# A change to a kernel

A Trainium2 kernel in raw Bass. Each change is traced through the code before it is run; then its result is given, and at the end why.

## The inputs

From the reference program:

~~~python
kernel_name = 'mk_adj_preln_d4_adj_r2_848ea0'
~~~

The reference program's inputs, by name, type and shape:

~~~text
x: float32 [64, 128, 384]
adj: float32 [64, 128, 128]
L0_gnn_Wq: float32 [384, 384]
L0_gnn_bq: float32 [384]
L0_gnn_Wk: float32 [384, 384]
L0_gnn_bk: float32 [384]
L0_gnn_Wv: float32 [384, 384]
L0_gnn_bv: float32 [384]
L0_gnn_beta: float32 []
L1_gnn_W_left: float32 [384, 384]
L1_gnn_b_left: float32 [384]
L1_gnn_W_self: float32 [384, 384]
L1_gnn_b_self: float32 [384]
L1_gnn_W_right: float32 [384, 384]
L1_gnn_b_right: float32 [384]
L1_gnn_gamma: float32 [384]
L1_gnn_beta: float32 [384]
L2_gnn_Wl: float32 [2, 384, 384]
L2_gnn_bl: float32 [2, 384]
L2_gnn_Ws: float32 [2, 384, 384]
L2_gnn_bs: float32 [2, 384]
L2_gnn_Wr: float32 [2, 384, 384]
L2_gnn_br: float32 [2, 384]
L2_gnn_ln_w: float32 [2, 384]
L2_gnn_ln_b: float32 [2, 384]
L3_gnn_Wq: float32 [384, 384]
L3_gnn_Wk: float32 [384, 384]
L3_gnn_Wv: float32 [384, 384]
L3_gnn_bv: float32 [384]
L3_gnn_Wo: float32 [384, 384]
L3_gnn_bo: float32 [384]
~~~

## The kernel

This version passes the check below. Parts that the changes do not touch are left out, as marked.

~~~python
from contextlib import ExitStack
import numpy as np
import concourse.bass as bass
from concourse import mybir
F32 = mybir.dt.float32
F16 = mybir.dt.float16
I32 = mybir.dt.int32
ALU = mybir.AluOpType
ACT = mybir.ActivationFunctionType
AX = mybir.AxisListType
G = 64
P = 128
D = 384
C = D // P
H = 12
HD = D // H
HC = P // HD
VW = HD + 2
EPS_PRE = 1e-5
# ... lines 20 to 25 stand in the diff
    return slice(c * P, (c + 1) * P)
class Turn:
    def __init__(self, eng, phase, t, values=None):
        self.eng, self.phase, self.t, self.values = eng, phase, t, values
# ... lines 30 to 38 left out
    def done(self, k=0, each=1, base=None):
        base = self.phase.base if base is None else base
        return self._value(self._affine(self.t, each, each * (k + 1 + base)))
    def graph(self, k=0):
        return self._value(self.phase.graph_of(self._affine(self.t, 1, k)))
    def graph_done(self, k=0, base=0):
        return self._value(self._affine(self.phase.graph_of(self._affine(self.t, 1, k)), 1, 1 + base))
    def kind(self, k=0):
        return self.phase.kind_of(self._affine(self.t, 1, k))
    def has(self, k):
        return not isinstance(self.t, int) or 0 <= self.t + k < self.phase.tasks
    def slot(self, k=0):
        return (self.t + k) % 2 if isinstance(self.t, int) else (self.t[1] + k) % 2
class Phase:
    tasks = G
    def __init__(self, base=0, first=2, after=0):
        self.base, self.first, self.after = base, first, after
# ... lines 56 to 59 left out
    def run(self, eng, step):
# ... lines 61 to 66 left out
        for t in range(self.tasks - 2, self.tasks + self.after):
            step(Turn(eng, self, t))
class TwoLayerPhase(Phase):
    tasks = 2 * G
    def kind_of(self, t):
        if isinstance(t, int):
            return "first" if t == 0 or (t % 2 and t < self.tasks - 1) else "second"
        return "first" if t[1] % 2 else "second"
# ... lines 75 to 81 stand in the diff
            step(Turn(eng, self, t))
        with eng.Fori(2, G - 1) as i:
# ... lines 84 to 90 stand in the diff
        return
    eng.wait_ge(sem, value)
def three_products(pe, out, stat, move, first=True, last=True):
    pe.matmul(out, stat[0], move[0], start=first, stop=False)
    pe.matmul(out, stat[0], move[1], start=False, stop=False)
    return pe.matmul(out, stat[1], move[0], start=False, stop=last)
def build(nc, ins, out):
    with ExitStack() as ctx:
        def sb(stack, name, shape, dt=F32):
            return stack.enter_context(nc.sbuf_tensor(name, shape, dt))
# ... lines 101 to 108 left out
        raw_bias = sb(ctx, "raw_bias", [P, 10, D])
        ident = sb(ctx, "identity", [P, P])
        beside = sb(ctx, "right_of_left_of_diagonal", [P, 2, P])
        minus_half = sb(ctx, "minus_half", [P, 1])
        ones16 = sb(ctx, "ones16", [P, P], F16)
        adj_tile = sb(ctx, "adj_tile", [P, 2, P])
# ... lines 115 to 118 left out
        scale = sb(ctx, "weight_scale", [P, 4])
        unscale = sb(ctx, "weight_unscale", [P, 4])
# ... lines 121 to 124 left out
        def wait_apart(eng, *awaited):
            eng.wait_ge(tables_ready, 1)
            for semaphore, value in awaited:
                wait(eng, semaphore, value)
        def load_weights(sp, matrices, biases):
            for k, name in enumerate(matrices):
                src = name if not isinstance(name, str) else ins[name]
                sp.dma_start(raw[:, k], src.rearrange("(c p) n -> p c n", p=P)).then_inc(weights_loaded, 16)
            for k, name in enumerate(biases):
                src = name if not isinstance(name, str) else ins[name]
                if len(src.shape) == 0 or src.shape[-1] == 1:
                    sp.dma_start(raw_bias[:, k, 0:1], src.partition_broadcast(P)).then_inc(weights_loaded, 16)
# ... lines 137 to 143 stand in the diff
            n_prepared, n_turned, n_split = prepared["phases"], prepared["turned"], prepared["split"]
            prepared["phases"] += 1
            group_of = {k: g for g, (ms, _) in enumerate(groups) for k in ms}
            work = [(k, c) for k in sorted(group_of) for c in range(C)]
# ... lines 148 to 151 left out
            with nc.Block() as block:
                if load:
                    @block.sync
                    def _(sp):
                        load_weights(sp, *load)
                @block.gpsimd
                def _(pool):
                    if tables:
                        made = sem("tables_made")
                        pool.memset(ident[:, :], 0.0).then_inc(made, 1)
# ... lines 162 to 169 left out
                        pool.affine_select(out=beside[:, 1, :], in_=beside[:, 1, :], compare_op=ALU.is_gt, fill=0.0,
                                           base=0, pattern=[[1, P]], channel_multiplier=-1).then_inc(tables_ready, 1)
# ... lines 172 to 174 left out
                def _(dve):
                    def link(ins_):
                        prepared["chain"] += 1
                        ins_.then_inc(dve_chain, 1)
                        dve.wait_ge(dve_chain, prepared["chain"])
                    link(dve.memset(amax[:, :, :], 0.0))
                    dve.wait_ge(weights_loaded, weights_asked[0] if not load else 16 * (len(load[0]) + len(load[1])))
                    last = None
                    for g, (ms, bs) in enumerate(groups):
                        for n, k in enumerate(ms):
                            last = dve.tensor_reduce(amax[:, g, n:n + 1], raw[:, k], AX.XY, ALU.max,
                                                     apply_absolute_value=True)
                        for n, k in enumerate(bs):
                            last = dve.tensor_reduce(amax[:, g, len(ms) + n:len(ms) + n + 1], raw_bias[:, k], AX.X,
# ... lines 189 to 192 left out
                    link(dve.tensor_scalar(pow2[:, :].bitcast(I32), gall[:, :].bitcast(I32), EXPONENT, None,
                                           ALU.bitwise_and))
                    link(dve.tensor_scalar(pow2[:, :], pow2[:, :], 2.0 ** -60, None, ALU.max))
                    link(dve.reciprocal(scale[:, :], pow2[:, :]))
# ... lines 197 to 206 stand in the diff
                        g = group_of[k]
                        dve.scalar_tensor_tensor(out=w_lo[:, k, c], in0=src, scalar=scale[:, g:g + 1],
                                                 in1=w_hi[:, k, c], op0=ALU.mult, op1=ALU.subtract).then_inc(lo_ready, 1)
                    if extra:
                        extra(dve, link)
                @block.scalar
                def _(act):
                    act.wait_ge(scaled, n_prepared + 1)
                    for n, (k, c) in enumerate(work):
# ... lines 216 to 219 left out
                        act.activation(w_hi[:, k, c], src, ACT.Copy, scale=scale[:, g:g + 1]).then_inc(hi_ready, 1)
                if transposed:
                    @block.tensor
                    def _(pe):
# ... lines 224 to 231 left out
        def attention(tag, w_hi, w_lo, last_layer, next_load, bias_rows=None, v_bias=None, minus_beta=None, out_bias=None):
            with ExitStack() as s:
                h = sb(s, f"{tag}_h", [P, D])
                hT = [sb(s, f"{tag}_hT_{a}", [P, 2, D], F16) for a in ("hi", "lo")]
                qT = [sb(s, f"{tag}_qT_{a}", [P, D], F16) for a in ("hi", "lo")]
                kT = [sb(s, f"{tag}_kT_{a}", [P, D], F16) for a in ("hi", "lo")]
                v = [sb(s, f"{tag}_v_{a}", [P, 2, H, VW], F16) for a in ("hi", "lo")]
# ... lines 239 to 242 left out
                pT = [sb(s, f"{tag}_pT_{a}", [P, H, P], F16) for a in ("hi", "lo")]
# ... lines 244 to 254 left out
                    oT = [sb(s, f"{tag}_oT_{a}", [P, D], F16) for a in ("hi", "lo")]
# ... lines 256 to 295 left out
                with nc.Block() as block:
# ... lines 297 to 307 left out
                            sp.dma_start(adj_tile[:, n_.slot(k), :], ins["adj"][n_.graph(k)]).then_inc(adj_loaded, 16)
# ... lines 309 to 338 left out
                        def add_to_x(n_, k):
                            wait(pool, attended_ready, n_.done(k))
                            wait(pool, x_done, n_.done(k - 1))
                            pool.tensor_tensor(xsum[:, :], attended[:, :], v_bias[:, :], ALU.add).then_inc(xsum_ready, 1)
                            wait_apart(pool, (xsum_ready, n_.done(k)))
                            g = n_.graph(k)
                            pool.tensor_tensor(x[:, g, :], x[:, g, :], xsum[:, :], ALU.add).then_inc(x_done, 1)
# ... lines 346 to 377 left out
                        def turned_hi(n_, k):
                            wait(act, v_psum, n_.done(k - 2))
                            wait(act, hT_psum, n_.done(k))
                            act.activation(hT[0][:, n_.slot(k), :], hT_bank[:, 0:D], ACT.Copy).then_inc(hT_hi, 1)
# ... lines 382 to 441 left out
                        def stats(n_, k):
                            if not last_layer:
                                wait_apart(dve, (x_loaded, n_.done(k, 16)))
                            dve.bn_stats(bn[:, :], x[:, n_.graph(k), :]).then_inc(stats_done, 1)
                        def mean_var(n_, k):
                            wait_apart(dve, (stats_done, n_.done(k)))
                            dve.bn_aggr(mv[:, :], bn[:, :]).then_inc(mean_ready, 1)
                        def var_eps(n_, k):
                            wait(dve, ln_ready, n_.done(k - 1))
                            wait(dve, mean_ready, n_.done(k))
                            dve.tensor_scalar(ve[:, 0:1], mv[:, 1:2], EPS_PRE, None, ALU.add)
                            dve.tensor_scalar(ve[:, 1:2], mv[:, 0:1], -1.0, None, ALU.mult).then_inc(var_ready, 1)
# ... lines 454 to 466 left out
                        def turned_lo(n_, k):
                            wait(dve, hT_hi, n_.done(k))
                            dve.tensor_tensor(hT[1][:, n_.slot(k), :], hT_bank[:, 0:D], hT[0][:, n_.slot(k), :],
                                              ALU.subtract).then_inc(hT_lo, 1)
# ... lines 471 to 592 left out
                    def _(pe):
                        pe.wait_ge(tables_ready, 1)
                        pe.wait_ge(setup, setups)
                        def turn_h(n_, k):
                            wait(pe, hT_lo, n_.done(k - 1))
                            if last_layer:
                                wait(pe, result_ready, n_.done(k - 4, base=0))
                            wait(pe, h_ready, n_.done(k))
                            for c in range(C):
                                mm = pe.transpose(hT_bank[:, c128(c)], h[:, c128(c)], ident[:, :])
                            mm.then_inc(hT_psum, 1)
# ... lines 604 to 613 left out
                        def project_v(n_, k):
                            wait(pe, v_lo, n_.done(k - 1))
                            if last_layer:
                                wait(pe, oT_lo, n_.done(k - 2, base=0))
# ... lines 618 to 621 left out
                        def score(n_):
# ... lines 623 to 629 left out
                            mm.then_inc(s_psum, 1)
# ... lines 631 to 651 left out
                        def project_out(n_, k):
                            wait(pe, oT_lo, n_.done(k, base=0))
# ... lines 654 to 659 left out
                        def step(n_):
# ... lines 661 to 675 left out
                            if n_.has(0):
                                wait(pe, max_ready[C - 1], n_.done())
# ... lines 678 to 687 left out
                                wait(pe, attended_ready, n_.done(-2))
                                attend(n_, -1)
                        phase.run(pe, step)
# ... lines 691 to 711 stand in the diff
                sides = sb(s, f"{tag}_sides", [P, 2, P])
                sidesv = [sb(s, f"{tag}_sides_{a}", [P, 2, P], F16) for a in ("hi", "lo")]
                cx = sb(s, f"{tag}_ctx", [P, D])
                o = sb(s, f"{tag}_o", [P, D])
                og = sb(s, f"{tag}_og", [P, D])
                ob = sb(s, f"{tag}_ob", [P, D])
                bn = sb(s, f"{tag}_bn", [P, 6])
                mv = sb(s, f"{tag}_mean_var", [P, 2])
                ve = sb(s, f"{tag}_var_eps", [P, 2])
# ... lines 721 to 738 stand in the diff
                group = {"only": 0, "first": 0, "second": 1}
                def hTs(n_, k, c):
                    return hT[0][:, n_.slot(k), c128(c)], hT[1][:, n_.slot(k), c128(c)]
                with nc.Block() as block:
                    @block.sync
# ... lines 744 to 752 stand in the diff
                        pool.wait_ge(tables_ready, 1)
                        def norm(n_, k):
                            wait(pool, d["var_ready"], n_.graph_done(k, graph_base))
                            wait(pool, d["h_ready"], n_.graph_done(k, graph_base - 1))
                            pool.tensor_tensor(ln[:, 0:1], ve[:, 0:1], minus_half[:, :], ALU.pow).then_inc(d["rstd_ready"], 1)
                            wait(pool, d["rstd_ready"], n_.graph_done(k, graph_base))
# ... lines 759 to 780 stand in the diff
                                if n_.kind(k - 1) == "first":
# ... lines 782 to 808 stand in the diff
                        act.wait_ge(tables_ready, 1)
                        def normed(n_, k):
                            wait_apart(act, (d["ln_ready"], n_.graph_done(k, graph_base)), (d["hT_psum"], n_.done(k - 1)))
                            act.activation(h[:, :], x[:, n_.graph(k), :], ACT.Relu, bias=ln[:, 1:2],
                                           scale=ln[:, 0:1]).then_inc(d["h_ready"], 1)
                        def turned_hi(n_, k):
# ... lines 815 to 827 stand in the diff
                            act.activation(o[:, :], cx[:, :], ACT.Identity, bias=cln[:, 1:2],
                                           scale=cln[:, 0:1]).then_inc(d["o_ready"], 1)
                        def second_input(n_, k):
                            wait(act, d["tail_ready"], n_.done(k))
                            wait(act, d["hT_psum"], n_.done(k + 1))
                            act.activation(h2[:, :], ob[:, :], ACT.Relu).then_inc(d["h2_ready"], 1)
                        def step(n_):
                            if isinstance(n_.t, int) and n_.t == 0:
# ... lines 836 to 862 stand in the diff
                            dve.tensor_scalar(ve[:, 1:2], mv[:, 0:1], -1.0, None, ALU.mult).then_inc(d["var_ready"], 1)
                        def turned_lo(n_, k):
                            wait(dve, d["hT_hi"], n_.done(k))
                            dve.tensor_tensor(hT[1][:, n_.slot(k), :], hT_bank[:, 0:D], hT[0][:, n_.slot(k), :],
                                              ALU.subtract).then_inc(d["hT_lo"], 1)
                        def row_max(n_):
                            wait(dve, d["u_psum"], n_.done())
                            dve.tensor_reduce(nraw[:, :], u_bank[:, 0:P], AX.X, ALU.max, negate=True).then_inc(d["rmax_ready"], 1)
                            wait(dve, d["rmax_ready"], n_.done())
                            dve.tensor_scalar(nmax[:, :], nraw[:, :], scalev, None, ALU.mult).then_inc(d["nmax_ready"], 1)
                        def mask(n_):
                            wait(dve, d["adj_loaded"], n_.done(0, 16))
# ... lines 875 to 945 stand in the diff
                        def turn_h(n_, k):
                            if n_.kind(k) == "second":
                                wait(pe, d["h2_ready"], n_.graph_done(k))
                                src = h2
                            else:
                                wait(pe, d["h_ready"], n_.graph_done(k, graph_base))
# ... lines 952 to 955 left out
                        def similarity(n_):
                            wait(pe, d["hT_lo"], n_.done())
                            for c in range(C):
                                mm = three_products(pe, u_bank[:, 0:P], hTs(n_, 0, c), hTs(n_, 0, c),
                                                    first=c == 0, last=c == C - 1)
# ... lines 961 to 991 stand in the diff
              ["L1_gnn_b_left", "L1_gnn_b_self", "L1_gnn_b_right", "L1_gnn_gamma", "L1_gnn_beta"])
        L2 = ([ins[f"L2_gnn_W{w}"][n] for n in (0, 1) for w in "lsr"],
              [ins[f"L2_gnn_{b}"][n] for n in (0, 1) for b in ("bl", "bs", "br", "ln_w", "ln_b")])
        L3 = (["L3_gnn_Wq", "L3_gnn_Wk", "L3_gnn_Wv", "L3_gnn_Wo"], ["L3_gnn_bv", "L3_gnn_bo"])
# ... lines 996 to 1037 stand in the diff
            bvT = sb(s, "L3_bvT", [P, C, P])
            bvT16 = [sb(s, f"L3_bvT_{a}", [P, C, P], F16) for a in ("hi", "lo")]
            prepare("W3", w_hi, w_lo, [([0], []), ([1], []), ([2], []), ([3], [])], True)
            turned, split, summed = sem("bv_turned"), sem("bv_split"), sem("bv_summed")
            with nc.Block() as block:
                @block.tensor
                def _(pe):
# ... lines 1045 to 1053 left out
                def _(dve):
# ... lines 1055 to 1058 left out
                    dve.tensor_tensor(bvT16[1][:, :, :], turned_bv, bvT16[0][:, :, :], ALU.subtract).then_inc(split, 1)
# ... lines 1060 to 1082 left out
~~~

## The check

Each version is built for the chip and then run in the instruction-level simulator with its race detector on. The run must end, and the outputs must be finite and agree with the reference within bounds. A version can fail by a data race, a semaphore race, a deadlock, NaN or inf, wrong values, a read of memory that it has not written, or a refusal by the build. The simulator fills memory that was never written with NaN and refuses most reads of bytes that still belong to an earlier tile.

## Change 1, to the kernel above

~~~diff
--- before.py
+++ after.py
@@ -20,6 +20,7 @@
 EPS_LN = 1e-12
 MASKED = -9e15
 LOWEST = -3.4e38
+SMALLEST = 1e-37
 EXPONENT = 0x7F800000
 TOP = 8.0
 def c128(c):
@@ -75,7 +76,6 @@
     def graph_of(self, t):
         if isinstance(t, int):
             return t // 2 + t % 2 if self.kind_of(t) == "first" else (t - 1) // 2 if t % 2 else t // 2 - 1
-        assert t[0] == 2
         return (1, (t[1] + 1) // 2) if t[1] % 2 else (1, t[1] // 2 - 1)
     def run(self, eng, step):
         for t in (0, 1, 2):
@@ -84,7 +84,7 @@
             values = {"i": i}
             step(Turn(eng, self, (2, -1), values))
             step(Turn(eng, self, (2, 0), values))
-        for t in (self.tasks - 3, self.tasks - 2, self.tasks - 1):
+        for t in range(self.tasks - 3, self.tasks + self.after):
             step(Turn(eng, self, t))
 def wait(eng, sem, value):
     if isinstance(value, int) and value <= 0:
@@ -137,7 +137,15 @@
                 else:
                     sp.dma_start(raw_bias[:, k], src.partition_broadcast(P)).then_inc(weights_loaded, 16)
             weights_asked[0] += 16 * (len(matrices) + len(biases))
-        def prepare(tag, w_hi, w_lo, groups, transposed, scaled_biases=(), extra=None, load=None, tables=False):
+        def split_bias_rows(dve, link, rows, high, low, biases):
+            dve.memset(rows[:, :, :], 0.0)
+            for n, (k, g) in enumerate(biases):
+                link(dve.tensor_scalar(high[:, :], raw_bias[:, k], scale[:, g:g + 1], None, ALU.mult))
+                link(dve.scalar_tensor_tensor(out=low[:, :], in0=raw_bias[:, k], scalar=scale[:, g:g + 1],
+                                              in1=high[:, :], op0=ALU.mult, op1=ALU.subtract))
+                dve.tensor_copy(rows[0:1, n, :], high[0:1, :])
+                dve.tensor_copy(rows[32:33, n, :], low[32:33, :])
+        def prepare(tag, w_hi, w_lo, groups, transposed, extra=None, load=None, tables=False):
             reduced, scaled, dve_chain = sem("w_amax"), sem("w_scaled"), sem("w_chain")
             all_max = sem("w_all_max")
             turned, hi_ready, lo_ready = sem("w_turned"), sem("w_hi"), sem("w_lo")
@@ -197,10 +205,6 @@
                     dve.tensor_scalar(scale[:, :], scale[:, :], TOP, None, ALU.mult)
                     dve.tensor_scalar(unscale[:, :], pow2[:, :], 1.0 / TOP, None, ALU.mult).then_inc(scaled, 1)
                     dve.wait_ge(scaled, n_prepared + 1)
-                    for k, g, dst in scaled_biases:
-                        last = dve.tensor_scalar(dst, raw_bias[:, k], scale[:, g:g + 1], None, ALU.mult)
-                    if scaled_biases:
-                        link(last)
                     for n, (k, c) in enumerate(work):
                         dve.wait_ge(hi_ready, n_split + n + 1)
                         src = banks[n % 6][:, 0:D] if transposed else raw[:, k, c]
@@ -691,21 +695,19 @@
         d = {}
         for name in ("adj_loaded", "stats_done", "mean_ready", "var_ready", "rstd_ready", "ln_ready", "h_ready", "h2_ready",
                      "hT_psum", "hT_hi", "hT_lo", "u_psum", "rmax_ready", "nmax_ready", "p_ready", "e_ready", "diag_ready",
-                     "den_ready", "recip_ready", "row_ready", "row2_ready",
-                     "l_psum", "l_sum", "l_hi", "l_lo", "r_psum", "r_sum", "r_hi", "r_lo", "s_psum", "s_sum",
+                     "den_ready", "scaled_den_ready", "eps_ready",
+                     "l_psum", "l_hi", "l_lo", "r_psum", "r_hi", "r_lo", "s_psum", "own_ready",
                      "eT_psum", "a_sum", "a_hi", "a_lo", "c_psum", "ctx_ready", "cstats_done", "cmean_ready", "cvar_ready",
-                     "crstd_ready", "cscale_ready", "cln_ready", "o_ready", "gained", "tail_ready", "x_done"):
+                     "crstd_ready", "cln_ready", "o_ready", "gained", "tail_ready", "x_done"):
             d[name] = None
-        def directed(tag, phase, graph_base, w_hi, w_lo, tables, next_load):
+        def directed(tag, phase, graph_base, w_hi, w_lo, bias_rows, tables, next_load):
             with ExitStack() as s:
                 h = sb(s, f"{tag}_h", [P, D])
                 h2 = sb(s, f"{tag}_h2", [P, D])
                 hT = [sb(s, f"{tag}_hT_{a}", [P, 2, D], F16) for a in ("hi", "lo")]
-                left = sb(s, f"{tag}_left", [P, D])
-                right = sb(s, f"{tag}_right", [P, D])
-                own = sb(s, f"{tag}_own", [P, D])
                 leftv = [sb(s, f"{tag}_left_{a}", [P, D], F16) for a in ("hi", "lo")]
                 rightv = [sb(s, f"{tag}_right_{a}", [P, D], F16) for a in ("hi", "lo")]
+                own = sb(s, f"{tag}_own_weighted", [P, D])
                 e = sb(s, f"{tag}_e", [P, P])
                 em = sb(s, f"{tag}_e_masked", [P, P])
                 junk = sb(s, f"{tag}_junk", [P, P])
@@ -721,18 +723,16 @@
                 ln = sb(s, f"{tag}_ln_scale_bias", [P, 2])
                 cbn = sb(s, f"{tag}_cbn", [P, 6])
                 cmv = sb(s, f"{tag}_cmean_var", [P, 2])
-                cve = sb(s, f"{tag}_cvar_eps", [P, 2, 2])
-                crstd = sb(s, f"{tag}_crstd", [P, 1])
+                cve = sb(s, f"{tag}_cvar_eps", [P, 2])
                 cln = sb(s, f"{tag}_cln_scale_bias", [P, 2])
                 nraw = sb(s, f"{tag}_nraw", [P, 1])
                 nmax = sb(s, f"{tag}_nmax", [P, 1])
                 zsum = sb(s, f"{tag}_zsum", [P, 1])
                 tsum = sb(s, f"{tag}_tsum", [P, 1])
-                diag = sb(s, f"{tag}_diag", [P, 2])
+                diag = sb(s, f"{tag}_diag", [P, 1])
                 den = sb(s, f"{tag}_den", [P, 1])
-                recip = sb(s, f"{tag}_recip", [P, 1])
-                row = sb(s, f"{tag}_row", [P, 2])
-                row2 = sb(s, f"{tag}_row2", [P, 1])
+                scaled_den = sb(s, f"{tag}_scaled_den", [P, 1])
+                eps = sb(s, f"{tag}_eps", [P, 1])
                 scalev = float(D) ** -0.5
                 hT_bank, u_bank, l_bank, r_bank, e_bank, s_bank, c_bank = banks[0:7]
                 W = {"only": 0, "first": 0, "second": 3}
@@ -744,9 +744,10 @@
                     def _(sp):
                         load_weights(sp, *next_load)
                         def step(n_):
-                            before, read = n_.done(-1, 16), n_.done(-2)
-                            wait_apart(sp, (d["adj_loaded"], before), (d["e_ready"], read))
-                            sp.dma_start(adj_tile[:, n_.slot(), :], ins["adj"][n_.graph()]).then_inc(d["adj_loaded"], 16)
+                            if n_.has(0):
+                                before, read = n_.done(-1, 16), n_.done(-2)
+                                wait_apart(sp, (d["adj_loaded"], before), (d["e_ready"], read))
+                                sp.dma_start(adj_tile[:, n_.slot(), :], ins["adj"][n_.graph()]).then_inc(d["adj_loaded"], 16)
                         phase.run(sp, step)
                     @block.gpsimd
                     def _(pool):
@@ -759,22 +760,18 @@
                             pool.tensor_tensor(ln[:, 1:2], ve[:, 1:2], ln[:, 0:1], ALU.mult).then_inc(d["ln_ready"], 1)
                         def ctx_norm(n_, k):
                             wait(pool, d["cvar_ready"], n_.done(k))
-                            wait(pool, d["cscale_ready"], n_.done(k - 1))
-                            pool.tensor_tensor(crstd[:, :], cve[:, n_.slot(k), 0:1], minus_half[:, :], ALU.pow)\
-                                .then_inc(d["crstd_ready"], 1)
+                            wait(pool, d["o_ready"], n_.done(k - 1))
+                            pool.tensor_tensor(cln[:, 0:1], cve[:, 0:1], minus_half[:, :], ALU.pow).then_inc(d["crstd_ready"], 1)
                             wait(pool, d["crstd_ready"], n_.done(k))
-                            wait(pool, d["o_ready"], n_.done(k - 1))
-                            pool.tensor_tensor(cln[:, 0:1], row[:, n_.slot(k):n_.slot(k) + 1], crstd[:, :], ALU.mult)\
-                                .then_inc(d["cscale_ready"], 1)
-                            wait(pool, d["cscale_ready"], n_.done(k))
-                            pool.tensor_tensor(cln[:, 1:2], cve[:, n_.slot(k), 1:2], cln[:, 0:1], ALU.mult).then_inc(d["cln_ready"], 1)
-                        def low(n_, hi_sem, lo_sem, full, pair):
-                            wait(pool, hi_sem, n_.done())
-                            pool.tensor_tensor(pair[1], full, pair[0], ALU.subtract).then_inc(lo_sem, 1)
+                            pool.tensor_tensor(cln[:, 1:2], cve[:, 1:2], cln[:, 0:1], ALU.mult).then_inc(d["cln_ready"], 1)
+                        def sides_lo(n_):
+                            wait(pool, d["a_hi"], n_.done())
+                            pool.tensor_tensor(sidesv[1][:, :, :], sides[:, :, :], sidesv[0][:, :, :],
+                                               ALU.subtract).then_inc(d["a_lo"], 1)
                         def gain(n_, k):
                             wait(pool, d["o_ready"], n_.done(k))
                             wait(pool, d["tail_ready"], n_.done(k - 1))
-                            pool.tensor_tensor(og[:, :], o[:, :], tables[n_.kind(k)][3], ALU.mult).then_inc(d["gained"], 1)
+                            pool.tensor_tensor(og[:, :], o[:, :], tables[n_.kind(k)][0], ALU.mult).then_inc(d["gained"], 1)
                         def offset(n_, k):
                             wait(pool, d["gained"], n_.done(k))
                             if n_.has(k - 1):
@@ -782,27 +779,21 @@
                                     wait(pool, d["h2_ready"], n_.graph_done(k - 1))
                                 else:
                                     wait(pool, d["x_done"], n_.graph_done(k - 1, graph_base))
-                            pool.tensor_tensor(ob[:, :], og[:, :], tables[n_.kind(k)][4], ALU.add).then_inc(d["tail_ready"], 1)
+                            pool.tensor_tensor(ob[:, :], og[:, :], tables[n_.kind(k)][1], ALU.add).then_inc(d["tail_ready"], 1)
                         def step(n_):
                             if isinstance(n_.t, int) and n_.t == 0:
                                 norm(n_, 0)
                                 norm(n_, 1)
                             if n_.has(-1):
                                 ctx_norm(n_, -1)
-                            low(n_, d["l_hi"], d["l_lo"], left[:, :], (leftv[0][:, :], leftv[1][:, :]))
+                            if n_.has(0):
+                                sides_lo(n_)
                             if n_.has(-1):
                                 gain(n_, -1)
-                            low(n_, d["a_hi"], d["a_lo"], sides[:, :, :], (sidesv[0][:, :, :], sidesv[1][:, :, :]))
-                            if n_.has(-1):
                                 offset(n_, -1)
-                            low(n_, d["r_hi"], d["r_lo"], right[:, :], (rightv[0][:, :], rightv[1][:, :]))
                             if n_.has(2) and n_.kind(2) != "second":
                                 norm(n_, 2)
                         phase.run(pool, step)
-                        end = Turn(pool, phase, phase.tasks)
-                        ctx_norm(end, -1)
-                        gain(end, -1)
-                        offset(end, -1)
                     @block.scalar
                     def _(act):
                         act.preload_act_table(ACT.Exp)
@@ -815,13 +806,22 @@
                             wait(act, d["hT_psum"], n_.done(k))
                             act.activation(hT[0][:, n_.slot(k), :], hT_bank[:, 0:D], ACT.Copy).then_inc(d["hT_hi"], 1)
                         def exponent(n_):
-                            wait(act, d["row2_ready"], n_.done(-1))
                             wait(act, d["nmax_ready"], n_.done())
+                            wait(act, d["den_ready"], n_.done(-1))
                             act.activation(e[:, :], u_bank[:, 0:P], ACT.Exp, bias=nmax[:, 0:1], scale=scalev,
                                            accum_out=zsum[:, :]).then_inc(d["p_ready"], 1)
-                        def high(n_, sum_sem, hi_sem, full, pair):
-                            wait(act, sum_sem, n_.done())
-                            act.activation(pair[0], full, ACT.Copy).then_inc(hi_sem, 1)
+                        def values_hi(n_, psum_sem, hi_sem, bank, hi):
+                            wait(act, d["c_psum"], n_.done(-1))
+                            wait(act, psum_sem, n_.done())
+                            act.activation(hi, bank[:, 0:D], ACT.Copy).then_inc(hi_sem, 1)
+                        def sides_hi(n_):
+                            wait(act, d["a_sum"], n_.done())
+                            act.activation(sidesv[0][:, :, :], sides[:, :, :], ACT.Copy).then_inc(d["a_hi"], 1)
+                        def weighted_own(n_):
+                            wait(act, d["s_psum"], n_.done())
+                            wait(act, d["diag_ready"], n_.done())
+                            wait(act, d["ctx_ready"], n_.done(-1))
+                            act.activation(own[:, :], s_bank[:, 0:D], ACT.Copy, scale=diag[:, 0:1]).then_inc(d["own_ready"], 1)
                         def norm_ctx(n_, k):
                             wait(act, d["cln_ready"], n_.done(k))
                             wait(act, d["gained"], n_.done(k - 1))
@@ -836,27 +836,32 @@
                                 normed(n_, 0)
                                 turned_hi(n_, 0)
                                 normed(n_, 1)
-                            exponent(n_)
+                            if n_.has(0):
+                                exponent(n_)
+                                values_hi(n_, d["l_psum"], d["l_hi"], l_bank, leftv[0][:, :])
+                                sides_hi(n_)
                             if n_.has(-1):
                                 norm_ctx(n_, -1)
-                            high(n_, d["l_sum"], d["l_hi"], left[:, :], (leftv[0][:, :],))
-                            high(n_, d["a_sum"], d["a_hi"], sides[:, :, :], (sidesv[0][:, :, :],))
-                            high(n_, d["r_sum"], d["r_hi"], right[:, :], (rightv[0][:, :],))
+                            if n_.has(0):
+                                values_hi(n_, d["r_psum"], d["r_hi"], r_bank, rightv[0][:, :])
+                            if n_.has(1):
+                                turned_hi(n_, 1)
+                            if n_.has(0):
+                                weighted_own(n_)
                             if n_.has(-1) and n_.kind(-1) == "first":
                                 second_input(n_, -1)
-                            if n_.has(1):
-                                turned_hi(n_, 1)
                             if n_.has(2) and n_.kind(2) != "second":
                                 normed(n_, 2)
                         phase.run(act, step)
-                        norm_ctx(Turn(act, phase, phase.tasks), -1)
                     @block.vector
                     def _(dve):
                         dve.wait_ge(tables_ready, 1)
                         def stats(n_, k):
                             dve.bn_stats(bn[:, :], x[:, n_.graph(k), :]).then_inc(d["stats_done"], 1)
+                        def mean_var(n_, k):
                             wait_apart(dve, (d["stats_done"], n_.graph_done(k, graph_base)))
                             dve.bn_aggr(mv[:, :], bn[:, :]).then_inc(d["mean_ready"], 1)
+                        def var_eps(n_, k):
                             wait(dve, d["ln_ready"], n_.graph_done(k, graph_base - 1))
                             wait(dve, d["mean_ready"], n_.graph_done(k, graph_base))
                             dve.tensor_scalar(ve[:, 0:1], mv[:, 1:2], EPS_PRE, None, ALU.add)
@@ -875,71 +880,94 @@
                             wait(dve, d["p_ready"], n_.done())
                             dve.tensor_tensor_reduce(em[:, :], e[:, :], adj_tile[:, n_.slot(), :], 1.0, 0.0, ALU.mult, ALU.add,
                                                      tsum[:, :]).then_inc(d["e_ready"], 1)
+                        def diagonal(n_):
                             wait(dve, d["e_ready"], n_.done())
                             dve.tensor_tensor_reduce(junk[:, :], em[:, :], ident[:, :], 1.0, 0.0, ALU.mult, ALU.add,
-                                                     diag[:, n_.slot():n_.slot() + 1]).then_inc(d["diag_ready"], 1)
+                                                     diag[:, :]).then_inc(d["diag_ready"], 1)
+                        def denominator(n_):
                             dve.scalar_tensor_tensor(out=den[:, :], in0=zsum[:, :], scalar=1e-10, in1=tsum[:, :],
                                                      op0=ALU.mult, op1=ALU.add).then_inc(d["den_ready"], 1)
-                        def row_scale(n_):
+                        def scaled_denominator(n_):
                             wait(dve, d["den_ready"], n_.done())
-                            dve.reciprocal(recip[:, :], den[:, :]).then_inc(d["recip_ready"], 1)
-                            wait(dve, d["recip_ready"], n_.done())
-                            r = row[:, n_.slot():n_.slot() + 1]
                             g = group[n_.kind()]
-                            dve.tensor_scalar(r, recip[:, :], unscale[:, g:g + 1], None, ALU.mult).then_inc(d["row_ready"], 1)
-                            wait(dve, d["row_ready"], n_.done())
-                            dve.tensor_tensor(row2[:, :], r, r, ALU.mult).then_inc(d["row2_ready"], 1)
-                        def biased(n_, bank, psum_sem, sum_sem, free_sem, full, b):
-                            wait(dve, free_sem, n_.done(-1))
-                            wait(dve, psum_sem, n_.done())
-                            dve.tensor_tensor(full, bank[:, 0:D], b, ALU.add).then_inc(sum_sem, 1)
+                            dve.tensor_scalar(scaled_den[:, :], den[:, :], scale[:, g:g + 1], None,
+                                              ALU.mult).then_inc(d["scaled_den_ready"], 1)
+                        def scaled_eps(n_):
+                            wait(dve, d["scaled_den_ready"], n_.done())
+                            dve.scalar_tensor_tensor(out=eps[:, :], in0=scaled_den[:, :], scalar=EPS_LN, in1=scaled_den[:, :],
+                                                     op0=ALU.mult, op1=ALU.mult).then_inc(d["eps_ready"], 1)
                         def part_sides(n_):
                             wait(dve, d["a_lo"], n_.done(-1))
                             wait(dve, d["eT_psum"], n_.done())
                             dve.tensor_tensor(sides[:, :, :], e_bank[:, 0:P].unsqueeze(1).to_broadcast([P, 2, P]),
                                               beside[:, :, :], ALU.mult).then_inc(d["a_sum"], 1)
-                        def context(n_):
-                            wait(dve, d["s_sum"], n_.done())
-                            wait(dve, d["o_ready"], n_.done(-1))
-                            wait(dve, d["c_psum"], n_.done())
-                            dve.scalar_tensor_tensor(out=cx[:, :], in0=own[:, :], scalar=diag[:, n_.slot():n_.slot() + 1],
-                                                     in1=c_bank[:, 0:D], op0=ALU.mult, op1=ALU.add).then_inc(d["ctx_ready"], 1)
-                            wait_apart(dve, (d["ctx_ready"], n_.done()))
+                        def values_lo(n_, hi_sem, lo_sem, bank, pair):
+                            wait(dve, hi_sem, n_.done())
+                            dve.tensor_tensor(pair[1][:, :], bank[:, 0:D], pair[0][:, :], ALU.subtract).then_inc(lo_sem, 1)
+                        def context(n_, k):
+                            wait(dve, d["own_ready"], n_.done(k))
+                            wait(dve, d["o_ready"], n_.done(k - 1))
+                            wait(dve, d["c_psum"], n_.done(k))
+                            dve.tensor_tensor(cx[:, :], c_bank[:, 0:D], own[:, :], ALU.add).then_inc(d["ctx_ready"], 1)
+                        def context_stats(n_, k):
+                            wait_apart(dve, (d["ctx_ready"], n_.done(k)))
                             dve.bn_stats(cbn[:, :], cx[:, :]).then_inc(d["cstats_done"], 1)
-                            wait_apart(dve, (d["cstats_done"], n_.done()))
+                        def context_mean_var(n_, k):
+                            wait_apart(dve, (d["cstats_done"], n_.done(k)))
                             dve.bn_aggr(cmv[:, :], cbn[:, :]).then_inc(d["cmean_ready"], 1)
-                            wait(dve, d["cmean_ready"], n_.done())
-                            dve.tensor_scalar(cve[:, n_.slot(), 0:1], cmv[:, 1:2], row2[:, 0:1], EPS_LN, ALU.mult, ALU.add)
-                            dve.tensor_scalar(cve[:, n_.slot(), 1:2], cmv[:, 0:1], -1.0, None, ALU.mult)\
-                                .then_inc(d["cvar_ready"], 1)
+                        def context_var_eps(n_, k):
+                            wait(dve, d["cln_ready"], n_.done(k - 1))
+                            wait(dve, d["eps_ready"], n_.done(k))
+                            wait(dve, d["cmean_ready"], n_.done(k))
+                            dve.tensor_scalar(cve[:, 0:1], cmv[:, 1:2], eps[:, 0:1], SMALLEST, ALU.add, ALU.max)
+                            dve.tensor_scalar(cve[:, 1:2], cmv[:, 0:1], -1.0, None, ALU.mult).then_inc(d["cvar_ready"], 1)
                         def add_to_x(n_, k):
                             wait(dve, d["tail_ready"], n_.done(k))
                             g = n_.graph(k)
                             dve.scalar_tensor_tensor(out=x[:, g, :], in0=ob[:, :], scalar=0.0, in1=x[:, g, :],
                                                      op0=ALU.max, op1=ALU.add).then_inc(d["x_done"], 1)
                         def step(n_):
+                            stats_ahead = n_.has(2) and n_.kind(2) != "second"
                             if isinstance(n_.t, int) and n_.t == 0:
-                                stats(n_, 0)
-                                turned_lo(n_, 0)
-                                stats(n_, 1)
-                            b = tables[n_.kind()]
-                            row_max(n_)
-                            if n_.has(2) and n_.kind(2) != "second":
+                                for k in (0, 1):
+                                    stats(n_, k)
+                                    mean_var(n_, k)
+                                    var_eps(n_, k)
+                                    if k == 0:
+                                        turned_lo(n_, 0)
+                            if n_.has(-1):
+                                context(n_, -1)
+                            if n_.has(0):
+                                row_max(n_)
+                            if n_.has(-1):
+                                context_stats(n_, -1)
+                            if n_.has(0):
+                                mask(n_)
+                            if n_.has(-1):
+                                context_mean_var(n_, -1)
+                            if n_.has(0):
+                                diagonal(n_)
+                            if n_.has(-1):
+                                context_var_eps(n_, -1)
+                            if n_.has(0):
+                                denominator(n_)
+                                part_sides(n_)
+                                scaled_denominator(n_)
+                                values_lo(n_, d["l_hi"], d["l_lo"], l_bank, leftv)
+                                scaled_eps(n_)
+                            if n_.has(-2) and n_.kind(-2) != "first":
+                                add_to_x(n_, -2)
+                            if stats_ahead:
                                 stats(n_, 2)
-                            mask(n_)
-                            biased(n_, l_bank, d["l_psum"], d["l_sum"], d["l_lo"], left[:, :], b[0])
-                            row_scale(n_)
-                            part_sides(n_)
-                            biased(n_, r_bank, d["r_psum"], d["r_sum"], d["r_lo"], right[:, :], b[2])
+                            if n_.has(0):
+                                values_lo(n_, d["r_hi"], d["r_lo"], r_bank, rightv)
+                            if stats_ahead:
+                                mean_var(n_, 2)
                             if n_.has(1):
                                 turned_lo(n_, 1)
-                            if n_.has(-1) and n_.kind(-1) != "first":
-                                add_to_x(n_, -1)
-                            wait(dve, d["s_psum"], n_.done())
-                            dve.tensor_tensor(own[:, :], s_bank[:, 0:D], b[1], ALU.add).then_inc(d["s_sum"], 1)
-                            context(n_)
+                            if stats_ahead:
+                                var_eps(n_, 2)
                         phase.run(dve, step)
-                        add_to_x(Turn(dve, phase, phase.tasks), -1)
                     @block.tensor
                     def _(pe):
                         pe.wait_ge(tables_ready, 1)
@@ -961,31 +989,33 @@
                             mm.then_inc(d["u_psum"], 1)
                         def project(n_, part, bank, ready):
                             w = W[n_.kind()] + part
+                            pe.matmul(bank[:, 0:D], ones16[:, :], bias_rows[:, w, :], start=True, stop=False)
                             for c in range(C):
                                 mm = three_products(pe, bank[:, 0:D], hTs(n_, 0, c), (w_hi[:, w, c], w_lo[:, w, c]),
-                                                    first=c == 0, last=c == C - 1)
+                                                    first=False, last=c == C - 1)
                             mm.then_inc(ready, 1)
                         def step(n_):
                             if isinstance(n_.t, int) and n_.t == 0:
                                 turn_h(n_, 0)
-                            similarity(n_)
-                            project(n_, 0, l_bank, d["l_psum"])
-                            wait(pe, d["e_ready"], n_.done())
-                            pe.transpose(e_bank[:, 0:P], em[:, :], ident[:, :]).then_inc(d["eT_psum"], 1)
-                            project(n_, 2, r_bank, d["r_psum"])
-                            if n_.has(1):
-                                turn_h(n_, 1)
-                            wait(pe, d["s_sum"], n_.done(-1))
-                            project(n_, 1, s_bank, d["s_psum"])
-                            wait(pe, d["ctx_ready"], n_.done(-1))
-                            wait(pe, d["a_lo"], n_.done())
-                            wait(pe, d["l_lo"], n_.done())
-                            three_products(pe, c_bank[:, 0:D], (sidesv[0][:, 0, :], sidesv[1][:, 0, :]),
-                                           (leftv[0][:, :], leftv[1][:, :]), first=True, last=False)
-                            wait(pe, d["r_lo"], n_.done())
-                            three_products(pe, c_bank[:, 0:D], (sidesv[0][:, 1, :], sidesv[1][:, 1, :]),
-                                           (rightv[0][:, :], rightv[1][:, :]), first=False, last=True)\
-                                .then_inc(d["c_psum"], 1)
+                            if n_.has(0):
+                                similarity(n_)
+                                project(n_, 0, l_bank, d["l_psum"])
+                                wait(pe, d["e_ready"], n_.done())
+                                pe.transpose(e_bank[:, 0:P], em[:, :], ident[:, :]).then_inc(d["eT_psum"], 1)
+                                project(n_, 2, r_bank, d["r_psum"])
+                                if n_.has(1):
+                                    turn_h(n_, 1)
+                                wait(pe, d["own_ready"], n_.done(-1))
+                                project(n_, 1, s_bank, d["s_psum"])
+                                wait(pe, d["ctx_ready"], n_.done(-1))
+                                wait(pe, d["a_lo"], n_.done())
+                                wait(pe, d["l_lo"], n_.done())
+                                three_products(pe, c_bank[:, 0:D], (sidesv[0][:, 0, :], sidesv[1][:, 0, :]),
+                                               (leftv[0][:, :], leftv[1][:, :]), first=True, last=False)
+                                wait(pe, d["r_lo"], n_.done())
+                                three_products(pe, c_bank[:, 0:D], (sidesv[0][:, 1, :], sidesv[1][:, 1, :]),
+                                               (rightv[0][:, :], rightv[1][:, :]), first=False, last=True)\
+                                    .then_inc(d["c_psum"], 1)
                         phase.run(pe, step)
         L0 = (["L0_gnn_Wq", "L0_gnn_Wk", "L0_gnn_Wv"], ["L0_gnn_bq", "L0_gnn_bk", "L0_gnn_bv", "L0_gnn_beta"])
         L1 = (["L1_gnn_W_left", "L1_gnn_W_self", "L1_gnn_W_right"],
@@ -996,42 +1026,33 @@
         with ExitStack() as s:
             w_hi, w_lo = (sb(s, f"L0_w_{a}", [P, 3, C, D], F16) for a in ("hi", "lo"))
             bias_rows = sb(s, "L0_bias_rows", [P, 2, D], F16)
-            bias_hi = sb(s, "L0_bias_hi", [P, 2, D], F16)
-            bias_lo = sb(s, "L0_bias_lo", [P, 2, D], F16)
+            bias_hi, bias_lo = (sb(s, f"L0_bias_{a}", [P, D], F16) for a in ("hi", "lo"))
             raw_bias_v = sb(s, "L0_bias_v", [P, D])
             minus_beta = sb(s, "L0_minus_beta", [P, 1])
             def bias_operands(dve, link):
-                dve.memset(bias_rows[:, :, :], 0.0)
-                for n in (0, 1):
-                    link(dve.tensor_scalar(bias_hi[:, n, :], raw_bias[:, n], scale[:, n:n + 1], None, ALU.mult))
-                    link(dve.scalar_tensor_tensor(out=bias_lo[:, n, :], in0=raw_bias[:, n], scalar=scale[:, n:n + 1],
-                                                  in1=bias_hi[:, n, :], op0=ALU.mult, op1=ALU.subtract))
-                    dve.tensor_copy(bias_rows[0:1, n, :], bias_hi[0:1, n, :])
-                    dve.tensor_copy(bias_rows[32:33, n, :], bias_lo[32:33, n, :])
+                split_bias_rows(dve, link, bias_rows, bias_hi, bias_lo, ((0, 0), (1, 1)))
                 dve.tensor_copy(raw_bias_v[:, :], raw_bias[:, 2])
                 dve.tensor_scalar(minus_beta[:, :], raw_bias[:, 3, 0:1], -1.0, None, ALU.mult)
             prepare("W0", w_hi, w_lo, [([0], [0]), ([1], [1]), ([2], [])], False, extra=bias_operands, load=L0, tables=True)
             attention("L0", w_hi, w_lo, False, L1, bias_rows=bias_rows, v_bias=raw_bias_v, minus_beta=minus_beta)
         for name in d:
             d[name] = sem(f"dg_{name}")
-        def gain_tables(stack, tag, layers):
-            return {kind: [sb(stack, f"{tag}_{kind}_{b}", [P, D]) for b in ("left", "own", "right", "gain", "offset")]
-                    for kind in layers}
         for tag, phase, base, load, next_load, kinds in (
-                ("L1", Phase(0), 0, L1, L2, ("only",)),
-                ("L2", TwoLayerPhase(G), G, L2, L3, ("first", "second"))):
+                ("L1", Phase(0, after=2), 0, L1, L2, ("only",)),
+                ("L2", TwoLayerPhase(G, after=2), G, L2, L3, ("first", "second"))):
             with ExitStack() as s:
                 w_hi, w_lo = (sb(s, f"{tag}_w_{a}", [P, 3 * len(kinds), C, D], F16) for a in ("hi", "lo"))
-                tabs = gain_tables(s, tag, kinds)
-                def keep_tables(dve, link, tabs=tabs, kinds=kinds):
-                    for n, kind in enumerate(kinds):
-                        for m in (3, 4):
-                            dve.tensor_copy(tabs[kind][m][:, :], raw_bias[:, 5 * n + m])
+                bias_rows = sb(s, f"{tag}_bias_rows", [P, 3 * len(kinds), D], F16)
+                bias_hi, bias_lo = (sb(s, f"{tag}_bias_{a}", [P, D], F16) for a in ("hi", "lo"))
+                gain_offset = sb(s, f"{tag}_gain_offset", [P, len(kinds), 2, D])
+                def keep_biases(dve, link, kinds=kinds, rows=bias_rows, high=bias_hi, low=bias_lo, kept=gain_offset):
+                    split_bias_rows(dve, link, rows, high, low, [(5 * n + m, n) for n in range(len(kinds)) for m in range(3)])
+                    for n in range(len(kinds)):
+                        dve.tensor_copy(kept[:, n], raw_bias[:, 5 * n + 3:5 * n + 5])
                 prepare(f"W{tag}", w_hi, w_lo, [([3 * n, 3 * n + 1, 3 * n + 2], [5 * n, 5 * n + 1, 5 * n + 2])
-                                                for n in range(len(kinds))], True,
-                        scaled_biases=[(5 * n + m, n, tabs[kind][m][:, :]) for n, kind in enumerate(kinds) for m in (0, 1, 2)],
-                        extra=keep_tables)
-                directed(tag, phase, base, w_hi, w_lo, {k: [t[:, :] for t in v] for k, v in tabs.items()}, next_load)
+                                                for n in range(len(kinds))], True, extra=keep_biases)
+                directed(tag, phase, base, w_hi, w_lo, bias_rows,
+                         {kind: [gain_offset[:, n, m] for m in (0, 1)] for n, kind in enumerate(kinds)}, next_load)
         with ExitStack() as s:
             w_hi, w_lo = (sb(s, f"L3_w_{a}", [P, 4, C, D], F16) for a in ("hi", "lo"))
             out_bias = sb(s, "L3_out_bias", [P, D])
~~~

### Trace

1. The diff, hunk by hunk.
 - `SMALLEST` is added. The `t[0] == 2` assert is dropped. `TwoLayerPhase.run` ends at `self.tasks + self.after`.
 - `split_bias_rows` is added and `scaled_biases` removed from `prepare`. It touches `rows`, `high`, `low`.
 - The `directed` semaphores change: `own_ready`, `eps_ready`, `scaled_den_ready` come in, the `*_sum`, `row*` and `recip` ones go. `left`, `right`, `row`, `recip` go. `cve` and `diag` become single-buffered, and `eps` and `scaled_den` are new.
 - SP is guarded by `has(0)`. Pool computes only the `sides` low half, then `gain` and `offset`.
 - ACT: `values_hi` reads banks, `weighted_own` is new, and `turned_hi(n_, 1)` now comes before `second_input(n_, -1)`.
 - DVE: `context(k)` and its statistics run one task late, and `add_to_x` two late.
 - PE: a bias matmul opens each projection, and s_bank waits `own_ready`.
 - Setup: `bias_rows` and `gain_offset` for L1 and L2, with `after=2` in both phases.

2. Trip counts. `TwoLayerPhase`: t = 0, 1, 2; the loop with i = 2..62 gives t = 3..124; the tail gives 125..129. With 128 tasks, t = 128 has only `has(-1)` and `has(-2)`, and t = 129 only `has(-2)`. Task 127 gets its context at step 128 and `add_to_x` at 129. Task 0 is added by L1 at step 2. The dropped assert changes no number: (2,-3) gives (1,-1), for i=2 graph 1, which is task 1. Closed.

3. Bias rows. `dve.memset(rows...)` precedes two linked instructions, so it is complete before the copies. The linked `high` and `low` are complete before being copied. Matmul with `start=True` opens the bank, and the products use `first=False`, so they accumulate. Rows 0 and 32 carry the high and low parts and the others are zero. The operands are SBUF fp16 and the output is one 384-column fp32 run, under a bank. `kept[:, n]` is [P, 2, D], as is `raw_bias[:, 5n+3:5n+5]`. Closed.

4. Space in L2, per partition. Removed: ten [P, D] tables, 15360 bytes, and `left` and `right`, 3072. Added: `bias_rows` 4608, `bias_hi` and `bias_lo` 1536, `gain_offset` 6144. The total shrinks, so there is no space fault.

5. L1 buffers, task t against t+1.
 - `diag`: ACT reads it in `weighted_own(t)`, and DVE `diagonal(t+1)` comes after `context(t)`, which waited `own_ready`. 
 - `own`: ACT waits `ctx_ready` of t-1.
 - `e` and `zsum`: `exponent` waits `den_ready` of t-1, and that instruction follows a wait on `e_ready`.
 - `em`: `part_sides(t)` waited `eT_psum(t)` before `mask(t+1)`.
 - `eps`: written at step t, read by `context_var_eps(t)` at step t+1 after `eps_ready`, before `scaled_eps(t+1)`.
 - `cve`: rewritten after `cln_ready` of k-1. `cln`: rewritten after `o_ready` of k-1.
 - `leftv` and `rightv`: `values_hi` waits `c_psum` of t-1, and the low half follows the high.
 - `ob`: `offset(t-1)` waits `x_done` of t-2.
 Each rewrite has a covering wait.

6. L1 banks. l_bank and r_bank are refilled after PE waited `l_lo` and `r_lo`, the last reads. ACT's high read and DVE's low read of one bank are kept apart by `wait(dve, hi_sem, ...)`. s_bank waits `own_ready`, c_bank waits `ctx_ready`. u_bank is rewritten after `e_ready`, which follows `p_ready`. e_bank is rewritten after `a_lo`. The bank × quadrant rule of the Trainium skill's "PSUM — Partial Sum Buffer" is met here.

7. Can L1 block? At step t ACT needs, among others, nmax(t), c_psum(t-1), a_sum(t), cln(t-1), r_psum(t), hT_psum(t+1), s_psum(t). PE reaches `turn_h(t+1)` after `project` r, and needs only `h_ready(t+1)` from the previous ACT step, or the prologue. DVE's `add_to_x(t-2)` needs `tail_ready` from pool step t-1. Pool's `offset(t-1)` needs that add, which DVE reaches after `l_hi(t)`, already issued by ACT. No cycle in the "only" kind, since `second_input` is never called.

8. L2 adds the h2 path. Does the new ACT order still let h2 arrive? Take step t = 1. Task 2 is "second" by `kind_of(2)`: 2 is neither 0 nor odd. Its graph is 2//2 - 1 = 0.
 - PE at step 1: `if n_.has(1): turn_h(n_, 1)`, where `wait(pe, d["h2_ready"], n_.graph_done(k))` asks for graph 0 + 1 = 1. Only after it can task 2's transposes raise `hT_psum`.
 - `h2_ready` is incremented in one place, `second_input`. L1 never calls it, so the count on entering L2 is 0. ACT step 0 has no task -1. The first call is at step 1 for task 0, kind "first".
 - ACT at step 1 now runs: `exponent`, `values_hi` l, `sides_hi`, `norm_ctx(0)`, `values_hi` r, then `turned_hi(n_, 1)`, then `weighted_own`, then `second_input(n_, -1)`.
 - `turned_hi(n_, 1)` holds `wait(act, d["hT_psum"], n_.done(k))`: with base 64 this is 1 + 1 + 1 + 64 = 67. L1 left 64, and tasks 0 and 1 bring 66. The 67th is task 2's turn.

9. Is there another way to 67 or to h2_ready 1? `hT_psum` is raised once per `turn_h`; PE runs tasks 0 and 1 at step 0 and task 2 at step 1, which waits. ACT cannot pass a wait to reach `second_input` further along its own stream. The removed lines had `second_input` before `turned_hi`, so this edge is new. The cycle is PE waiting `h2_ready` ≥ 1, from ACT, while ACT waits `hT_psum` ≥ 67, from PE.

10. Could a later trip have escaped it? At a steady step s even, `second_input(s-1)` feeds task s+2, turned at step s+1, so there the new order would work. Only graph 0, with first task 0 and second task 2, has the gap of two. Step 1 is unavoidable in the unrolled head.

11. Weighing. The L1 walk leaves no earlier fault: its bias, epsilon and single-buffer changes are covered by waits. The L2 block stops on every schedule at step 1, with ACT and PE waiting on each other and DVE, Pool and SP piling up behind. Forecast: a deadlock.

Verdict before the run: it deadlocks (chance of passing: 3 in 100).

### Result

The version failed with a data race.

~~~text
RaceCondition: Single-core race (core 0)
WRITE(L0_bias_hi) without proper synchronization with prior op READ(L0_bias_hi) which is DVE instruction #25, but this WRITE is only synchronized with DVE instructions through #24.
Prior Instruction I-118 : DVE TensorCopy wait:S[w_chain]>=7 out=[dt.float16@L0_bias_rows_set:[[768, 1], [1, 384]]] in=[dt.float16@L0_bias_hi_set:[[384, 1], [1, 384]]] 
Current Instruction I-120 : DVE TensorScalarPtr out=[dt.float16@L0_bias_hi_set:[[384, 128], [1, 384]]] in=[dt.float32@raw_bias_set+384:[[3840, 128], [1, 384]], dt.float32@weight_scale_set+1:[[4, 128], [1, 1]]] op0=AluOpType.mult reverse0=False op1=AluOpType.bypass reverse1=False apply_transpose=False is_tensor_scalar_addr=False is_scalar_tensor_tensor=False is_tensor_tensor_scan=False negate_second_output=False  update:S[w_chain]++1
~~~

## Trying a fix

The race is in `split_bias_rows`, which step 3 closed. For n = 0, I-118, DVE instruction #25, copies `L0_bias_hi` into row 0. Its wait for `w_chain` 7 covers DVE only through #24, the `low` product. Neither copy is linked, so I-120, the n = 1 `tensor_scalar`, overwrites `high` while #25 may still read. The change set it off by making `bias_hi` one [P, D] tile instead of [P, 2, D]. Linking the second copy covers both copies before the next round, keeps the small tile, and serves L1 and L2 through the same helper. The stop of step 8 lies behind: `turned_hi(n_, 1)` precedes `second_input`. Contrary to step 10 it recurs at step 126, where task 127 needs task 125's `h2`. `second_input` must come first.

~~~diff
--- before.py
+++ after.py
@@ -145,5 +145,5 @@
                                               in1=high[:, :], op0=ALU.mult, op1=ALU.subtract))
                 dve.tensor_copy(rows[0:1, n, :], high[0:1, :])
-                dve.tensor_copy(rows[32:33, n, :], low[32:33, :])
+                link(dve.tensor_copy(rows[32:33, n, :], low[32:33, :]))
         def prepare(tag, w_hi, w_lo, groups, transposed, extra=None, load=None, tables=False):
             reduced, scaled, dve_chain = sem("w_amax"), sem("w_scaled"), sem("w_chain")
@@ -845,10 +845,10 @@
                             if n_.has(0):
                                 values_hi(n_, d["r_psum"], d["r_hi"], r_bank, rightv[0][:, :])
+                            if n_.has(-1) and n_.kind(-1) == "first":
+                                second_input(n_, -1)
                             if n_.has(1):
                                 turned_hi(n_, 1)
                             if n_.has(0):
                                 weighted_own(n_)
-                            if n_.has(-1) and n_.kind(-1) == "first":
-                                second_input(n_, -1)
                             if n_.has(2) and n_.kind(2) != "second":
                                 normed(n_, 2)
~~~

The linked copy makes each round wait for both reads; `link` counts its own increments, so no total shifts. `second_input(t-1)` now needs only `tail_ready(t-1)` and `hT_psum(t)`. The tail needs `o_ready(t-1)` and an earlier `h2_ready` or `x_done`, none of which waits for turn t+1, so no cycle forms. The main risk is a fault in L1 or L2 hidden behind the early race; the printed waits show none, so a pass is likely. Chance of passing: 83 in 100.

The patched version passed the check.

The run confirms both hunks together, not on a chip; neither ran alone, so the deadlock was never seen. The link cures the race. The other hunk orders more than needed: only steps 1 and 126 want `second_input(n_, -1)` first, yet at even steps 2 to 124 too `turned_hi` and `weighted_own` now queue behind its `tail_ready` wait, which gives up the change's new ACT order there.

## Why change 1 failed

The replaced code needed no wait there, since each trip had its own bytes, `bias_hi[:, n, :]`.

By the Trainium skill VectorE's queue is strict FIFO, and the passing check accepts that the second copy's completion covers the first.

Chip harm is unclear: the skill's VectorE page measures stale reads after a write, cured by one intervening op, and this is a write after a read.

The trace in hindsight. Step 3 went wrong. It says "The linked `high` and `low` are complete before being copied" and closes, which tests only read after write within one trip. The removed `bias_hi[:, n, :]` beside the new `[P, D]` tile, with two unlinked copies at the loop's end, showed the overwrite. Step 5 walked such rewrites for the `directed` buffers only. Step 11 therefore forecast the L2 stop, though the L0 setup comes earlier. Its statement that the bias changes are covered by waits is false: L1 calls the same helper for three biases, with the same two unlinked copies.

The deadlock of steps 8 and 9 follows from the printed waits but was not run, since the race ended the run. Step 10 is false that only graph 0 has a gap of two: graph 63, with tasks 125 and 127, has it too. Step 1 has a slip without effect on the verdict: it says that the `*_sum` semaphores go, but `a_sum` stays.

To carry over. When a change folds a per-trip buffer into one shared by all trips of a raw Bass loop, check each engine's last read in one trip against the first write of the next, even on one engine, and find the semaphore wait or explicit drain before that write that covers the read's completion.
